# A change to a kernel

A Trainium2 kernel in raw Bass. Each change is traced through the code before it is run; then its result is given, and at the end why.

## The inputs

The reference program's inputs, by name, type and shape:

~~~text
x: float32 [32, 256, 128]
adj: float32 [32, 256, 256]
L0_gnn_epsilon: float32 []
L0_gnn_W1: float32 [128, 512]
L0_gnn_b1: float32 [512]
L0_gnn_rms_weight: float32 [512]
L0_gnn_W2: float32 [512, 128]
L0_gnn_b2: float32 [128]
L0_ffn_W_gat: float32 [128, 16]
L0_ffn_att_src: float32 [4, 4]
L0_ffn_att_dst: float32 [4, 4]
L0_ffn_b_gat: float32 [16]
L0_ffn_ln_gamma: float32 [16]
L0_ffn_ln_beta: float32 [16]
L0_ffn_W1: float32 [4, 128, 256]
L0_ffn_b1: float32 [4, 256]
L0_ffn_W2: float32 [4, 256, 128]
L0_ffn_b2: float32 [4, 128]
L0_ffn_edge_index: int32 [2, 524288]
~~~

## The kernel

This version passes the check below. Parts that the changes do not touch are left out, as marked.

~~~python
from contextlib import ExitStack
import concourse.bass as bass
from concourse import mybir
P = 128
GRAPHS, NODES, D = 32, 256, 128
H = 512
M = GRAPHS * NODES
TILES = M // P
EXPERTS, HEADS, F = 4, 4, 256
HK = HEADS * EXPERTS
EDGES = 524288
ECOLS = EDGES // P
ETILES = ECOLS + TILES
QUARTER = ECOLS // 4
ROW = 2 * HEADS + HK
OWN = M // P
SEG, KEEP1, REAL1, GROUP2, KEEP2, SENT = 128, 56, 24, 4, 56, 320
LIST, WINDOW = 480, 16
BKEYS = P * WINDOW
SEG_B, KEEP_B1, GROUP_B2, KEEP_B2, OWNED = 128, 40, 4, 104, 384
CHUNKS = OWNED // P
BATCH = 16
K_REAL, K_FAR = 2048, 1 << 23
FARCOLS = (ECOLS // SEG) * KEEP1
FB = 14
ACC = HEADS + HK
LN_EPS, RMS_EPS = 1e-5, 1e-6
LOW = -1e30
HC = H // P
FC = EXPERTS * F // P
GROUP, PAIR = 2 * P, 2
ARENA = 8 * OWNED * 2 + OWNED * ROW + 12 * OWNED
GROUPS = M // GROUP
KEPT = GROUPS // 4
EO = EXPERTS * D
BLOCK, SLOTS = 3, 4
BLOCKS = (GROUPS - KEPT) // BLOCK
VECTOR_BLOCKS = BLOCKS - 1
def build(nc, x, adj, eps, W1, b1, rms_w, W2, b2, W_gat, att_src, att_dst, b_gat, ln_g, ln_b,
          We1, be1, We2, be2, edges, out):
    fp32, i32, bf16 = mybir.dt.float32, mybir.dt.int32, mybir.dt.bfloat16
    ALU, ACT, AX = mybir.AluOpType, mybir.ActivationFunctionType, mybir.AxisListType
    ctx = ExitStack()
    with ctx:
        def sb(name, shape, dt=fp32):
            return ctx.enter_context(nc.sbuf_tensor("sb_" + name, shape, dt))
        def pb(name, shape, dt=fp32):
            return ctx.enter_context(nc.psum_tensor("ps_" + name, shape, dt))
        def sem(name):
            return ctx.enter_context(nc.semaphore(name))
        table = nc.dram_tensor("table", [M + 1, ROW], fp32, kind="Internal").ap()
        state = nc.dram_tensor("state", [M + 1, ROW], fp32, kind="Internal").ap()
        ident = sb("ident", [P, P])
# ... lines 54 to 68 left out
        we1 = sb("we1", [P, EXPERTS, F])
        be1_c = sb("be1_c", [P, FC])
        we2 = sb("we2", [P, FC, D])
        be2_r = sb("be2_r", [P, EO])
        xs = sb("xs", [P, TILES, D])
        x2nT = sb("x2nT", [P, M])
        outputs = nc.dram_tensor("outputs", [(GROUPS - KEPT) * P, PAIR * EO], fp32, kind="Internal").ap()
        lists = nc.dram_tensor("lists", [P * LIST, 1], i32, kind="Internal").ap()
        arena = sb("arena", [P, ARENA])
        def region(at):
            def take(shape, dt=fp32):
                n = 1
                for k in shape:
                    n *= k
                words = n if dt in (fp32, i32) else (n + 1) // 2
                t = arena[:, take.at:take.at + words]
                take.at += words
                assert take.at <= ARENA, take.at
                t = t if dt == fp32 else t.bitcast(dt)
                letters = "abcd"[:len(shape)]
                if len(shape) > 1:
                    t = t.rearrange(f"p ({' '.join(letters)}) -> p {' '.join(letters)}",
                                    **{c: k for c, k in zip(letters[1:], shape[1:])})
                return t
            take.at = at
            return take
        src = x2nT[:, 0:ECOLS].bitcast(i32)
        dst = x2nT[:, ECOLS:2 * ECOLS].bitcast(i32)
        take = region(0)
# ... lines 98 to 110 left out
        take = region(shared)
# ... lines 112 to 118 left out
        take = region(keys_at + ECOLS)
# ... lines 120 to 123 left out
        take = region(0)
# ... lines 125 to 129 left out
        idxT = take([OWNED], i32)
        dloT = take([OWNED], bf16)
# ... lines 132 to 134 left out
        bw = take([8, OWNED])
        def parts_in(at):
            return region(at)([CHUNKS, BATCH, 3, ROW], bf16)
        part_words = CHUNKS * BATCH * 3 * ROW // 2
        parts = [parts_in(parts_at), parts_in(parts_at + part_words), parts_in(8 * OWNED)]
        hot_over_terms = region(0)([CHUNKS, OWN, BATCH], bf16)
        take = region(0)
        blev1 = take([BKEYS // SEG_B, KEEP_B1])
        blev2 = take([BKEYS // SEG_B // GROUP_B2 * KEEP_B2 + OWN])
        take = region(0)
        srcs = take([ETILES], i32)
        dsts = take([ETILES], i32)
        take = region(0)
        hh = [take([FC, GROUP]) for _ in range(2)]
        eo = take([2, PAIR, EO])
        assert take.at <= 2 * 8 * OWNED
        eo_back = region(ARENA - SLOTS * BLOCK * PAIR * EO)([SLOTS, BLOCK * PAIR, EO])
        eo_kept = x2nT[:, :].rearrange("p (t c) -> p t c", c=EO)
        iota_lo = sb("iota_lo", [P, P, FB], bf16)
        far_lo = sb("far_lo", [P, FARCOLS], bf16)
        far_hi = sb("far_hi", [P, FARCOLS], bf16)
# ... lines 156 to 170 left out
        var = sb("var", [P, 6])
        root = sb("root", [P, 6])
        nhalf = sb("nhalf", [P, 6])
        newt = sb("newt", [P, 6])
# ... lines 175 to 188 left out
        late = sb("late", [P, 2 * TILES * (ROW + HK)])
# ... lines 190 to 194 left out
        counted = late[:, 2 * FARCOLS:2 * FARCOLS + QUARTER]
        far_i = late[:, FARCOLS:2 * FARCOLS].bitcast(i32)
        bk = late[:, FARCOLS:FARCOLS + BKEYS]
        half_block = P * FB // 2
        hot_lo = [late[:, k * half_block:(k + 1) * half_block].bitcast(bf16).rearrange("p (n c) -> p n c", c=FB) for k in range(2)]
        hot_hi = [late[:, (4 + k) * half_block // 2:(5 + k) * half_block // 2].bitcast(bf16).rearrange("p (n c) -> p n c", c=FB)
                  for k in range(2)]
# ... lines 202 to 213 left out
        bank_T = ps_four[:, 0, :]
        bank_A = ps_four[:, 1, :]
        bank_O = ps_four[:, 2, :]
        bank_S = ps_four[:, 3, :]
# ... lines 218 to 221 left out
        ps_B = bank_O[:, 2 * D:2 * D + 2 * ROW]
        ps_F = bank_O[:, 0:TILES]
        ps_R, ps_X = bank_S[:, 0:NODES], bank_S[:, NODES:2 * NODES]
        halfH = [ps_H[:, k, 2 * j:2 * j + 2, :].rearrange("p a b -> p (a b)") for k in range(2) for j in range(2)]
        sums = [ps_H[:, :, :, :].rearrange("p a b n -> p (a b n)").rearrange("p (g w) -> p g w", g=4), ps_four[:, :, :]]
        banks = [bank_T[:, :], bank_A[:, :]] + halfH + [bank_O[:, :], bank_S[:, :]]
        names = ["valid_ready", "valid_counted", "prep", "sorted_", "sent_ready", "owners_ready", "above_counted", "above_in_psum", "windows_ready", "list_pad", "iotas", "hot_built",
# ... lines 229 to 235 left out
                 "x2nT_in_psum", "x2nT_ready", "tb_in_psum", "tb_ready", "weights", "const_a", "wcat_ready",
                 "state_init", "pool_const", "edges_loaded", "edges_ready", "sorted_over", "idx_ready", "dstf_ready",
                 "eq_ready", "as_in_psum", "mnew_ready", "ee_ready", "vals_ready", "sum_in_psum", "newrow_ready",
                 "setup_chain", "edge_chain", "gate_chain", "comb_chain", "ln1_stats", "ln1_mv", "ln2_stats",
                 "ln2_mv", "ms_ready", "newton", "root_ready", "rb_in_psum", "rb_ready", "gate_newton", "agg_in",
                 "gates_e", "gates_exp", "gates_ready", "hh_in_psum", "hh_ready", "eo_in_psum", "eo_used",
                 "combined", "others_combined", "sum_chain", "gated", "iota_done", "zero_done"]
# ... lines 243 to 249 left out
        eo_stored = [sem(f"eo_stored{p}") for p in range(2)]
# ... lines 251 to 255 left out
        out_g = outputs.rearrange("(g p) c -> g p c", p=P)
        out_b = outputs.rearrange("(b g p) c -> b p g c", g=BLOCK, p=P)
        tab_t = table[0:M, :].rearrange("(g u q) c -> g q u c", u=2, q=P)
        FIRST, LOOP_FROM, LOOP_TO, END = -2, 6, GRAPHS - 2, GRAPHS + 5
        def piped(eng, step):
            for i in range(FIRST, LOOP_FROM):
                step(i, i % 2)
            with eng.Fori(LOOP_FROM // 2, LOOP_TO // 2) as j:
                step(2 * j, 0)
                step(2 * j + 1, 1)
            for i in range(LOOP_TO, END):
                step(i, i % 2)
        def on(i, lag):
            return not isinstance(i, int) or 0 <= i - lag < GRAPHS
        def some(eng, semaphore, value, most=GRAPHS):
            if not isinstance(value, int):
                eng.wait_ge(semaphore, value)
            elif value > 0:
                eng.wait_ge(semaphore, value if most is None else min(value, most))
        def alone(eng):
            eng.wait_ge(s["pool_const"], 2)
        def half(i, p):
            return (i - p) // 2 if isinstance(i, int) else (i - p) >> 1
        def batch_rows(k):
            return rows.rearrange("p (c n) v -> p c n v", c=CHUNKS)[:, :, k * BATCH:(k + 1) * BATCH, :]
# ... lines 281 to 285 left out
        def _(sp):
# ... lines 287 to 291 left out
            for to, of in (
# ... lines 293 to 297 left out
                (we1[:, :, :], We1.rearrange("e d f -> d e f")),
                (be1_c[:, :], be1.rearrange("e (c p) -> p (e c)", p=P)),
                (we2[:, :, :], We2.rearrange("e (c p) d -> p (e c) d", p=P)),
                (be2_r[:, :], be2.rearrange("e d -> (e d)")[None, :].to_broadcast([P, EO])),
                (wcat[:, 2 * HEADS:ROW], W_gat),
                (att_r[:, 0, :], att_src.rearrange("h k -> (h k)")[None, :].to_broadcast([P, HK])),
                (att_r[:, 1, :], att_dst.rearrange("h k -> (h k)")[None, :].to_broadcast([P, HK])),
# ... lines 305 to 307 left out
            ):
                with nc.allow_non_contiguous_dma(reason="small constants"):
                    sp.dma_start(to, of).then_inc(s["weights"], 16)
                n += 1
            assert n == 16
            def step(i, p):
                q = 1 - p
                if on(i, -2):
                    some(sp, x_loaded[p], 16 * half(i + 2, p), None)
                    sp.dma_start(xs[:, bass.ds(2 * (i + 2), 2), :], x_t[bass.ds(i + 2, 1), :, :, :][0]).then_inc(x_loaded[p], 16)
                if on(i, -1):
                    some(sp, s["adjT_in_psum"], i)
                    sp.dma_start(adjs[:, q, :, :], adj_t[bass.ds(i + 1, 1), :, :, :][0]).then_inc(adj_loaded[q], 16)
                if on(i, 5):
                    sp.wait_ge(s["tb_ready"], i - 4)
                    sp.dma_start(tab_t[bass.ds(i - 5, 1), :, :, :][0], tb[:, q, :, :]).then_inc(tb_stored[q], 16)
            piped(sp, step)
            for p in range(2):
                sp.wait_ge(tb_stored[p], 16 * GRAPHS // 2)
            with nc.allow_non_contiguous_dma(reason="four columns of the table"):
                sp.dma_start(a_dst[:, :, :], table[0:M, HEADS:2 * HEADS].rearrange("(t q) c -> q t c", q=P)).then_inc(s["last_loaded"], 16)
            sp.dma_start(last_node[:, :], table[M - 1:M, :].to_broadcast([P, ROW])).then_inc(s["last_loaded"], 16)
            def ostore(g, p):
                sp.wait_ge(s["eo_used"], PAIR * g + PAIR)
                sp.dma_start(out_g[bass.ds(g, 1), :, :][0], eo[:, p, :, :].rearrange("p k c -> p (k c)")).then_inc(eo_stored[p], 16)
            with sp.Fori(0, (GROUPS - KEPT) // 2) as j:
                ostore(2 * j, 0)
                ostore(2 * j + 1, 1)
            sp.wait_ge(s["agg_out"], 8)
            sp.dma_start(agg[OWN:P, :, :], odd[:, :, :]).then_inc(s["odd_moved"], 16)
            sp.wait_ge(s["redo_ready"], 1)
            again = sp.value_load(redo[0:1, 0:1], min_val=0, max_val=1)
# ... lines 340 to 350 left out
            def rstore(g, n, signal):
                sp.dma_start(out_t[bass.ds(g, n), :, :, :].rearrange("g q u d -> q g u d"),
                             xs[:, bass.ds(PAIR * g, PAIR * n), :].rearrange("q (g u) d -> q g u d", g=n)).then_inc(signal, 16)
# ... lines 354 to 415 left out
                def gather(rows, source, column, signal):
                    pool.indirect_dma_start(rows[:, :], None, source, bass.IndirectOffsetOnAxis(ap=idx[:, column:column + 1], axis=0),
                                            bounds_check=last_row, oob_is_err=False).then_inc(signal, 16)
                def edge_tile(t, p):
                    done, indices = pool.to_reg(t + 1), pool.to_reg(2 * t + 2)
                    alone(pool)
                    pool.wait_ge(s["idx_ready"], indices)
                    gather(srow, table, 0, src_in[p])
                    gather(drow, table, 1, dst_in[p])
                    gather(strow, state, 1, state_in[p])
                    alone(pool)
                    pool.wait_ge(s["newrow_ready"], done)
                    pool.indirect_dma_start(state, bass.IndirectOffsetOnAxis(ap=sidx[:, 0:1], axis=0), newrow[:, :], None,
                                            bounds_check=last_row, oob_is_err=False).then_inc(row_stored[p], 16)
# ... lines 430 to 442 left out
        def _(pe):
# ... lines 444 to 514 left out
            nc.tensor.matmul(bank_S[:, 0:P], above[:, :], ident[:, :], start=True, stop=False)
            nc.tensor.matmul(bank_S[:, 0:P], ones[0:1, :], list_base[:, :], start=False, stop=True).then_inc(s["above_in_psum"], 1)
            piped(pe, step)
            for c in range(CHUNKS):
                pe.wait_ge(s["own_ready"], c + 1)
                for k in range(2):
                    last = nc.tensor.transpose(halfH[c][:, k * P:(k + 1) * P], bw[:, k, c * P:(c + 1) * P], ident[:, :])
                last.then_inc(s["idx_in_psum"], 1)
            obank = [bank_T[:, :], bank_A[:, :]]
            pe.wait_ge(s["idx_done"], CHUNKS)
            def experts(g, p, outs):
                def counts(b):
                    pe.wait_ge(s["hot_built"], 4 * g + b + 1)
                    for c in range(FB):
                        last = nc.tensor.matmul(ps_F, hot_lo[b % 2][:, :, c], hot_hi[b % 2][:, :, c],
                                                start=(isinstance(g, int) and g + b + c == 0),
                                                stop=(isinstance(g, int) and g == GROUPS - 1 and b == 3 and c == FB - 1))
                    last.then_inc(s["hot_used"], 1)
                more = not isinstance(g, int) or g < GROUPS
                for k in range(PAIR):
                    if more:
                        for e in (2 * k, 2 * k + 1):
                            some(pe, s["hh_ready"], 4 * g + e - 3, None)
                            for c in range(2):
                                last = nc.tensor.matmul(halfH[e][:, c * GROUP:(c + 1) * GROUP], we1[:, e, c * P:(c + 1) * P],
                                                        x2nT[:, bass.ds(g * GROUP, GROUP)], start=True, stop=True)
                            last.then_inc(s["hh_in_psum"], 1)
                        counts(2 * k)
                    if outs:
                        pe.wait_ge(s["hh_ready"], 4 * g)
                        some(pe, s["eo_used"], 2 * (g - 1) + k - 1, None)
                        for j in range(FC):
                            last = nc.tensor.matmul(obank[k][:, (j // 2) * D:(j // 2 + 1) * D], hh[1 - p][:, j, k * P:(k + 1) * P],
                                                    we2[:, j, :], start=(j % 2 == 0), stop=(j % 2 == 1))
                        last.then_inc(s["eo_in_psum"], 1)
                    if more:
                        counts(2 * k + 1)
            experts(0, 0, False)
            experts(1, 1, True)
            experts(2, 0, True)
            experts(3, 1, True)
            with pe.Fori(2, GROUPS // 2 - 1) as j:
                experts(2 * j, 0, True)
                experts(2 * j + 1, 1, True)
            experts(GROUPS - 2, 0, True)
            experts(GROUPS - 1, 1, True)
            experts(GROUPS, 0, True)
            pe.wait_ge(s["eo_used"], TILES)
            pe.wait_ge(s["far_added"], 1)
            pe.wait_ge(s["diff_ready"], 1)
            nc.tensor.matmul(bank_S[:, 0:1], ones[:, :], count[:, 3:4], start=True, stop=True).then_inc(s["total_in_psum"], 1)
            pe.wait_ge(s["redo_ready"], 1)
            pe.wait_ge(s["rows_in"], 16 * OWNED)
            pe.wait_ge(s["idx_done"], CHUNKS)
            for n in range(2 * HEADS):
                for c in range(CHUNKS):
# ... lines 571 to 593 left out
            with pe.If(again > 0):
                def edge_tile(t, p, j):
                    pe.wait_ge(s["dstf_ready"], t + 1)
                    pe.wait_ge(src_in[p], 16 * j + 16)
                    nc.tensor.matmul(bank_T[:, 0:P], dstf[:, 0:1].to_broadcast([P, P]), ident[:, :], start=True, stop=True)
                    for h in range(HEADS):
                        last = nc.tensor.matmul(halfH[0][:, h * P:(h + 1) * P], srow[:, h:h + 1].to_broadcast([P, P]),
                                                ident[:, :], start=True, stop=True)
                    last.then_inc(s["as_in_psum"], 1)
                    pe.wait_ge(s["vals_ready"], t + 1)
                    nc.tensor.matmul(bank_S[:, 0:ACC], eq[:, :], vals[:, :], start=True, stop=True).then_inc(s["sum_in_psum"], 1)
                with pe.Fori(0, ETILES // 2) as j:
                    edge_tile(2 * j, 0, j)
                    edge_tile(2 * j + 1, 1, j)
        @block.scalar
        def _(act):
# ... lines 610 to 622 left out
            act.wait_ge(s["list_pad"], 1)
            act.dma_start(lists.rearrange("(p c) one -> p (c one)", p=P), sent.bitcast(i32)).then_inc(s["lists_stored"], 16)
            act.wait_ge(s["above_in_psum"], 1)
            nc.scalar.activation(window_at[:, :], bank_S[:, 0:P], ACT.Identity, scale=0.5).then_inc(s["windows_ready"], 1)
            act.wait_ge(s["weights"], 16 * 16)
            act.wait_ge(s["pool_const"], 2)
            def step(i, p):
# ... lines 630 to 636 left out
                if on(i, 0):
                    act.wait_ge(s["aggT_in_psum"], i + 1)
                    some(act, s["h_in_psum"], i - 1)
                    nc.scalar.activation(aggT[:, p, :], ps_A, ACT.Identity).then_inc(s["aggT_ready"], 1)
                if on(i, 2):
                    act.wait_ge(s["rb_in_psum"], i - 1)
                    some(act, s["x2nT_in_psum"], i - 3)
                    some(act, s["u_ready"], i - 2)
                    nc.scalar.activation(rb[:, :], ps_R, ACT.Identity).then_inc(s["rb_ready"], 1)
                if on(i, 4):
                    act.wait_ge(s["x2nT_in_psum"], i - 3)
                    some(act, s["tb_in_psum"], i - 5)
                    nc.scalar.activation(x2nTc[:, p, :], ps_X, ACT.Identity)
                    nc.scalar.activation(x2nT[:, bass.ds((i - 4) * NODES, NODES)], ps_X,
                                         ACT.Identity).then_inc(s["x2nT_ready"], 1)
                if on(i, 2):
                    act.wait_ge(s["u_ready"], i - 1)
                    some(act, s["o_in_psum"], i - 3)
                    for c in range(HC):
                        last = nc.scalar.activation(ss[:, p, c, :], uu[:, p, c, :], ACT.Silu, scale=rms_c[:, c:c + 1])
                    last.then_inc(s["s_ready"], 1)
            piped(act, step)
            def experts(g, p):
                some(act, s["eo_in_psum"], 2 * g - 2, None)
                for e in range(EXPERTS):
                    act.wait_ge(s["hh_in_psum"], 4 * g + e + 1)
                    for c in range(2):
                        last = nc.scalar.activation(hh[p][:, 2 * e + c, :], halfH[e][:, c * GROUP:(c + 1) * GROUP], ACT.Gelu,
                                                    bias=be1_c[:, 2 * e + c:2 * e + c + 1])
                    last.then_inc(s["hh_ready"], 1)
            experts(0, 0)
            experts(1, 1)
            with act.Fori(1, GROUPS // 2) as j:
                experts(2 * j, 0)
                experts(2 * j + 1, 1)
            for n in range(8):
                act.wait_ge(s["terms_in_psum"], n + 1)
                nc.scalar.activation(terms[:, n, :], banks[n][:, 0:OWNED], ACT.Identity).then_inc(s["terms_ready"], 1)
            act.wait_ge(s["exp_in"], 1)
            nc.scalar.activation(terms[:, 0:HEADS, :], terms[:, 0:HEADS, :], ACT.Exp).then_inc(s["exp_done"], 1)
            for k in range(HEADS, 2 * HEADS):
                act.wait_ge(s["back_in_psum"], k + 1)
                nc.scalar.activation(rows[:, :, k], banks[k][:, 0:OWNED], ACT.Identity).then_inc(s["weights_back"], 1)
            for k in range(HEADS):
                nc.scalar.activation(rows[:, :, k], banks[k][:, 0:OWNED], ACT.Identity).then_inc(s["maxima_back"], 1)
            act.wait_ge(s["maxima_back"], HEADS)
            act.wait_ge(s["vals_made"], 1)
            def hi(k):
                if k >= 3:
                    act.wait_ge(s["agg_in_psum"], k - 2)
                nc.scalar.activation(parts[k % 3][:, :, :, 0, :], batch_rows(k), ACT.Identity).then_inc(s["hi_ready"], 1)
            hi(0)
            hi(1)
            for k in range(P // BATCH):
                act.wait_ge(s["rem_ready"], k + 1)
                nc.scalar.activation(parts[k % 3][:, :, :, 1, :], batch_rows(k), ACT.Identity).then_inc(s["mid_ready"], 1)
                if k + 2 < P // BATCH:
                    hi(k + 2)
# ... lines 695 to 717 left out
        def _(dve):
            V = nc.vector
            prep_n = [0]
            def plink(ins):
                prep_n[0] += 1
                ins.then_inc(s["prep"], 1)
                dve.wait_ge(s["prep"], prep_n[0])
# ... lines 725 to 740 left out
            def top(sources, outs, passes):
                for n in range(passes):
                    marks = []
                    for x_, o in zip(sources, outs):
                        V.max(o[:, 8 * n:8 * n + 8], x_).then_inc(s["sorted_"], 1)
                        sorts[0] += 1
                        marks.append(sorts[0])
                    for x_, o, mark in zip(sources, outs, marks):
                        dve.wait_ge(s["sorted_"], mark)
                        V.match_replace(x_, o[:, 8 * n:8 * n + 8], x_, 0.0).then_inc(s["sorted_"], 1)
                        sorts[0] += 1
                    dve.wait_ge(s["sorted_"], sorts[0])
            def take_keys(first, past):
                for g in range(0, ECOLS // SEG, 4):
                    top([keys[:, g + u, :] for u in range(4)], [lev1[:, g + u, first:past] for u in range(4)], (past - first) // 8)
# ... lines 756 to 769 left out
            setup = [0]
            def link1(ins):
                setup[0] += 1
                ins.then_inc(s["setup_chain"], 1)
                dve.wait_ge(s["setup_chain"], setup[0])
            dve.wait_ge(s["weights"], 16 * 16)
            dve.wait_ge(s["pool_const"], 2)
# ... lines 777 to 781 left out
                V.reduce_sum(wcat[:, k * HEADS:(k + 1) * HEADS],
                             watt[:, k, :].rearrange("p (h k) -> p h k", h=HEADS), AX.X).then_inc(s["wcat_ready"], 1)
            link1(V.memset(var[:, :], 1.0))
            def link(name, value, ins):
                ins.then_inc(s[name], 1)
                dve.wait_ge(s[name], value)
            def mean_var(k, n, src, stats, mvs):
                for u in range(2):
                    last = V.bn_stats(stats[:, u, :], src[u])
                last.then_inc(s[f"{k}_stats"], 1)
                alone(dve)
                dve.wait_ge(s[f"{k}_stats"], n)
                for u in range(2):
                    last = V.bn_aggr(mvs[:, u, :], stats[:, u, :])
                last.then_inc(s[f"{k}_mv"], 1)
            def rsqrt(name, v, y, w, scratch, count, fillers=()):
                n, fillers = [0], list(fillers)
                def chain(ins):
                    n[0] += 1
                    ins.then_inc(s[name], 1)
                    if fillers:
                        fillers.pop(0)()
                    dve.wait_ge(s[name], count * NEWTON_LINKS + n[0])
# ... lines 805 to 815 left out
            NEWTON_LINKS = 10
            def tiles(g):
                return [xs[:, bass.ds(2 * g + u, 1), :].squeeze(1) for u in range(2)]
            def step(i, p):
                q = 1 - p
                peeled = isinstance(i, int)
                if on(i, 0):
                    dve.wait_ge(s["adjT_in_psum"], i + 1)
                    if peeled:
                        some(dve, s["aggT_in_psum"], i - 1)
                    V.tensor_tensor(adjT[:, p, :, :].rearrange("p a b -> p (a b)"), bank_T[:, :], epsI[:, :], ALU.add).then_inc(s["adjT_ready"], 1)
                if on(i, -1):
                    if peeled:
# ... lines 829 to 839 left out
                    def table_out():
                        dve.wait_ge(s["tb_in_psum"], i - 4)
                        some(dve, tb_stored[q], 16 * half(i - 5, q), None)
                        V.tensor_copy(tb[:, q, :, :], ps_B.rearrange("p (u c) -> p u c", u=2)).then_inc(s["tb_ready"], 1)
                    fillers.append(table_out)
                if on(i, -2):
                    def load_stats():
                        alone(dve)
                        dve.wait_ge(x_loaded[p], 16 * half(i + 2, p) + 16)
                        V.bn_stats(st[:, 0, :], tiles(i + 2)[0])
                    def aggregate():
                        alone(dve)
                        dve.wait_ge(s["ln1_stats"], i + 3)
                        V.bn_aggr(mv[:, p, 0, :], st[:, 0, :])
                    fillers += [load_stats,
                                lambda: V.bn_stats(st[:, 1, :], tiles(i + 2)[1]).then_inc(s["ln1_stats"], 1)]
# ... lines 856 to 864 left out
                    V.tensor_copy(newt[:, 0:1], var[:, 0:1]).then_inc(s["ms_ready"], 1)
# ... lines 866 to 895 left out
            def slink(ins):
                own_n[0] += 1
                ins.then_inc(s["own_prep"], 1)
                dve.wait_ge(s["own_prep"], own_n[0])
# ... lines 900 to 912 left out
            for c in range(CHUNKS):
# ... lines 914 to 922 left out
                V.tensor_copy(dlo[:, at], bi[:, at])
                V.tensor_tensor(index[:, at], index[:, at].bitcast(i32), tmp[:, at], ALU.add).then_inc(s["own_ready"], 1)
                dve.wait_ge(s["idx_in_psum"], c + 1)
                V.tensor_copy(dloT[:, at], halfH[c][:, P:2 * P])
                V.tensor_copy(idxT[:, at], halfH[c][:, 0:P]).then_inc(s["idx_done"], 1)
            slink(V.tensor_scalar(empty, own, 0.0, None, ALU.is_equal))
            V.reduce_sum(count[:, 0:1], empty, AX.X)
            slink(V.tensor_scalar(nself, self_, -1.0, 1.0, ALU.mult, ALU.add))
# ... lines 931 to 937 left out
            plink(V.tensor_copy(far_lo[:, :], far_i))
            plink(V.tensor_scalar(far_i, k1, 7, None, ALU.logical_shift_right))
            plink(V.tensor_scalar(far_hi[:, :], far_i, -float(K_FAR >> 7), None, ALU.add))
            obank = [bank_T[:, :], bank_A[:, :]]
            def hot_block(b, k):
                if not isinstance(b, int) or b < FARCOLS // FB:
                    some(dve, s["hot_used"], b - 1, None)
                    V.tensor_tensor(hot_lo[k], far_lo[:, bass.ds(b * FB, FB)].unsqueeze(1).to_broadcast([P, P, FB]),
                                    iota_lo[:, :, :], ALU.is_equal)
                    V.tensor_tensor(hot_hi[k], far_hi[:, bass.ds(b * FB, FB)].unsqueeze(1).to_broadcast([P, OWN, FB]),
                                    iota_lo[:, 0:OWN, :], ALU.is_equal).then_inc(s["hot_built"], 1)
            def hots(g):
                for k in range(PAIR):
                    hot_block(4 * g + 2 * k + 2, 0)
                    if not isinstance(g, int) or g > 0:
                        eout(g - 1, k)
                    hot_block(4 * g + 2 * k + 3, 1)
            def eout(g, k):
                dve.wait_ge(s["eo_in_psum"], PAIR * g + k + 1)
                V.tensor_tensor(eout.to(g, k), obank[k], be2_r[:, :], ALU.add).then_inc(s["eo_used"], 1)
            def in_buffer(p):
                return lambda g, k: eo[:, p, k, :]
            def kept(g, k):
                return eo_kept[:, bass.ds(PAIR * (g - GROUPS + KEPT) + k, 1), :].squeeze(1)
            hot_block(0, 0)
            hot_block(1, 1)
            hots(0)
            eout.to = in_buffer(0)
            hots(1)
            eout.to = in_buffer(1)
            hots(2)
            with dve.Fori(1, (GROUPS - KEPT) // 2) as j:
                for p in range(2):
                    dve.wait_ge(eo_stored[p], 16 * j)
                    eout.to = in_buffer(p)
                    hots(2 * j + p + 1)
            eout.to = kept
            with dve.Fori((GROUPS - KEPT) // 2, GROUPS // 2 - 1) as j:
                hots(2 * j + 1)
                hots(2 * j + 2)
            hots(GROUPS - 1)
            eout(GROUPS - 1, 0)
            eout(GROUPS - 1, 1)
            dve.wait_ge(s["hot_used"], 4 * GROUPS)
            V.tensor_copy(far[:, :], ps_F).then_inc(s["far_added"], 1)
            dve.wait_ge(s["far_added"], 1)
            dve.wait_ge(s["valid_counted"], 4)
# ... lines 985 to 987 left out
            slink(V.tensor_tensor(count[:, 3:4], count[:, 3:4], count[:, 2:3], ALU.subtract))
            V.tensor_scalar(count[:, 3:4], count[:, 3:4], float(OWN - OWNED), None, ALU.add).then_inc(s["diff_ready"], 1)
            dve.wait_ge(s["total_in_psum"], 1)
            V.tensor_scalar(redo[:, :], bank_S[:, 0:1], 0.5, None, ALU.is_gt).then_inc(s["redo_ready"], 1)
            far_s, far_h = last_node[:, 0:HEADS], last_node[:, 2 * HEADS:ROW]
            NH = [P, TILES, HEADS]
# ... lines 994 to 1001 left out
            for p in range(2):
                dve.wait_ge(eo_stored[p], 16 * (GROUPS - KEPT) // 2)
            def hots_of(k):
                for c in range(CHUNKS):
                    last = V.tensor_tensor(hot[k % 2][:, c, :, :],
                                           dloT[:, c * P + BATCH * k:c * P + BATCH * (k + 1)].unsqueeze(1).to_broadcast([P, OWN, BATCH]),
                                           iota_batch, ALU.is_equal)
                last.then_inc(s["hots_built"], 1)
            slink(V.tensor_copy(iota_batch, iota_own[:, :].unsqueeze(2).to_broadcast([P, OWN, BATCH])))
            hots_of(0)
            SH = [P, HEADS, OWNED]
            def each(m):
                return m.unsqueeze(1).to_broadcast(SH)
# ... lines 1015 to 1039 left out
            def remainder(k):
                dve.wait_ge(s["hi_ready"], k + 1)
                V.tensor_tensor(batch_rows(k), batch_rows(k), parts[k % 3][:, :, :, 0, :], ALU.subtract).then_inc(s["rem_ready"], 1)
            def lowest(k):
                dve.wait_ge(s["mid_ready"], k + 1)
                V.tensor_tensor(parts[k % 3][:, :, :, 2, :], batch_rows(k), parts[k % 3][:, :, :, 1, :], ALU.subtract).then_inc(s["lo_ready"], 1)
            def take_bank(k):
                dve.wait_ge(s["agg_in_psum"], k + 1)
                by_part = sums[k % 2][0:OWN, :, 0:4 * 3 * ROW].rearrange("p g (t u s v) -> p g t u s v", u=2, s=3, v=ROW)
                tiles_ = slice(BATCH // 2 * k, BATCH // 2 * (k + 1))
                outs = [m[0:OWN, tiles_, :].rearrange("p (g t) v -> p g t v", g=4) for m in (agg, odd)]
                for u, o in enumerate(outs):
                    last = V.reduce_sum(o, by_part[:, :, :, u, :, :].rearrange("p g t s v -> p g t v s"), AX.X)
                last.then_inc(s["agg_out"], 1)
# ... lines 1054 to 1084 left out
            with dve.If(again > 0):
# ... lines 1086 to 1091 left out
                LINKS = 11
                def edge_tile(t, p, j):
                    k = [0]
                    def chain(ins):
                        k[0] += 1
                        ins.then_inc(s["edge_chain"], 1)
                        dve.wait_ge(s["edge_chain"], LINKS * t + k[0])
# ... lines 1099 to 1142 left out
            def glink(ins):
                gates_n[0] += 1
                ins.then_inc(s["gate_chain"], 1)
                dve.wait_ge(s["gate_chain"], gates_n[0])
            def heads(t):
                return t.rearrange("p t (h k) -> p t h k", h=HEADS)
            def over(t, shape, axis):
                return t.unsqueeze(axis).to_broadcast(shape)
# ... lines 1151 to 1202 left out
_INS = ["x", "adj", "L0_gnn_epsilon", "L0_gnn_W1", "L0_gnn_b1", "L0_gnn_rms_weight", "L0_gnn_W2", "L0_gnn_b2",
        "L0_ffn_W_gat", "L0_ffn_att_src", "L0_ffn_att_dst", "L0_ffn_b_gat", "L0_ffn_ln_gamma", "L0_ffn_ln_beta",
        "L0_ffn_W1", "L0_ffn_b1", "L0_ffn_W2", "L0_ffn_b2", "L0_ffn_edge_index"]
def kernel(**inputs):
# ... lines 1207 to 1212 left out
    for name in _INS:
# ... lines 1214 to 1217 left out
        args.append(nc.dram_tensor(f"in_{name}", a.shape, mb.dt.from_np(a.dtype), kind="ExternalInput").ap())
    args.append(nc.dram_tensor("out_x", (GRAPHS, NODES, D), mb.dt.float32, kind="ExternalOutput").ap())
# ... lines 1220 to 1223 left out
~~~

## The check

Each version is built for the chip and then run in the instruction-level simulator with its race detector on. The run must end, and the outputs must be finite and agree with the reference within bounds. A version can fail by a data race, a semaphore race, a deadlock, NaN or inf, wrong values, a read of memory that it has not written, or a refusal by the build. The simulator fills memory that was never written with NaN and refuses most reads of bytes that still belong to an earlier tile.

## Change 1, to the kernel above

~~~diff
--- before.py
+++ after.py
@@ -69,7 +69,9 @@
         we1 = sb("we1", [P, EXPERTS, F])
         be1_c = sb("be1_c", [P, FC])
         we2 = sb("we2", [P, FC, D])
-        be2_r = sb("be2_r", [P, EO])
+        be2_r = sb("be2_r", [1, EO])
+        be2_parts = sb("be2_parts", [1, 3, EO], bf16)
+        ones_row = sb("ones_row", [1, P], bf16)
         xs = sb("xs", [P, TILES, D])
         x2nT = sb("x2nT", [P, M])
         outputs = nc.dram_tensor("outputs", [(GROUPS - KEPT) * P, PAIR * EO], fp32, kind="Internal").ap()
@@ -139,9 +141,6 @@
         parts = [parts_in(parts_at), parts_in(parts_at + part_words), parts_in(8 * OWNED)]
         hot_over_terms = region(0)([CHUNKS, OWN, BATCH], bf16)
         take = region(0)
-        blev1 = take([BKEYS // SEG_B, KEEP_B1])
-        blev2 = take([BKEYS // SEG_B // GROUP_B2 * KEEP_B2 + OWN])
-        take = region(0)
         srcs = take([ETILES], i32)
         dsts = take([ETILES], i32)
         take = region(0)
@@ -195,6 +194,9 @@
         counted = late[:, 2 * FARCOLS:2 * FARCOLS + QUARTER]
         far_i = late[:, FARCOLS:2 * FARCOLS].bitcast(i32)
         bk = late[:, FARCOLS:FARCOLS + BKEYS]
+        sort_at = FARCOLS + BKEYS
+        blev1 = late[:, sort_at:sort_at + BKEYS // SEG_B * KEEP_B1].rearrange("p (g n) -> p g n", n=KEEP_B1)
+        blev2 = late[:, sort_at + BKEYS // SEG_B * KEEP_B1:sort_at + BKEYS // SEG_B * KEEP_B1 + BKEYS // SEG_B // GROUP_B2 * KEEP_B2 + OWN]
         half_block = P * FB // 2
         hot_lo = [late[:, k * half_block:(k + 1) * half_block].bitcast(bf16).rearrange("p (n c) -> p n c", c=FB) for k in range(2)]
         hot_hi = [late[:, (4 + k) * half_block // 2:(5 + k) * half_block // 2].bitcast(bf16).rearrange("p (n c) -> p n c", c=FB)
@@ -222,6 +224,7 @@
         ps_B = bank_O[:, 2 * D:2 * D + 2 * ROW]
         ps_F = bank_O[:, 0:TILES]
         ps_R, ps_X = bank_S[:, 0:NODES], bank_S[:, NODES:2 * NODES]
+        idx_bank = [bank_S[:, 0:2 * P], bank_S[:, 2 * P:4 * P]]
         halfH = [ps_H[:, k, 2 * j:2 * j + 2, :].rearrange("p a b -> p (a b)") for k in range(2) for j in range(2)]
         sums = [ps_H[:, :, :, :].rearrange("p a b n -> p (a b n)").rearrange("p (g w) -> p g w", g=4), ps_four[:, :, :]]
         banks = [bank_T[:, :], bank_A[:, :]] + halfH + [bank_O[:, :], bank_S[:, :]]
@@ -236,7 +239,7 @@
                  "x2nT_in_psum", "x2nT_ready", "tb_in_psum", "tb_ready", "weights", "const_a", "wcat_ready",
                  "state_init", "pool_const", "edges_loaded", "edges_ready", "sorted_over", "idx_ready", "dstf_ready",
                  "eq_ready", "as_in_psum", "mnew_ready", "ee_ready", "vals_ready", "sum_in_psum", "newrow_ready",
-                 "setup_chain", "edge_chain", "gate_chain", "comb_chain", "ln1_stats", "ln1_mv", "ln2_stats",
+                 "setup_chain", "be2_ready", "idx_out", "edge_chain", "gate_chain", "comb_chain", "ln1_stats", "ln1_mv", "ln2_stats",
                  "ln2_mv", "ms_ready", "newton", "root_ready", "rb_in_psum", "rb_ready", "gate_newton", "agg_in",
                  "gates_e", "gates_exp", "gates_ready", "hh_in_psum", "hh_ready", "eo_in_psum", "eo_used",
                  "combined", "others_combined", "sum_chain", "gated", "iota_done", "zero_done"]
@@ -256,6 +259,7 @@
         out_g = outputs.rearrange("(g p) c -> g p c", p=P)
         out_b = outputs.rearrange("(b g p) c -> b p g c", g=BLOCK, p=P)
         tab_t = table[0:M, :].rearrange("(g u q) c -> g q u c", u=2, q=P)
+        IDX_AFTER = ((1, 7, 0), (7, 10, 1), (10, 12, 2), (12, GROUPS // 2, None))
         FIRST, LOOP_FROM, LOOP_TO, END = -2, 6, GRAPHS - 2, GRAPHS + 5
         def piped(eng, step):
             for i in range(FIRST, LOOP_FROM):
@@ -298,7 +302,7 @@
                 (we1[:, :, :], We1.rearrange("e d f -> d e f")),
                 (be1_c[:, :], be1.rearrange("e (c p) -> p (e c)", p=P)),
                 (we2[:, :, :], We2.rearrange("e (c p) d -> p (e c) d", p=P)),
-                (be2_r[:, :], be2.rearrange("e d -> (e d)")[None, :].to_broadcast([P, EO])),
+                (be2_r[:, :], be2.rearrange("e d -> (e d)")[None, :]),
                 (wcat[:, 2 * HEADS:ROW], W_gat),
                 (att_r[:, 0, :], att_src.rearrange("h k -> (h k)")[None, :].to_broadcast([P, HK])),
                 (att_r[:, 1, :], att_dst.rearrange("h k -> (h k)")[None, :].to_broadcast([P, HK])),
@@ -515,21 +519,8 @@
             nc.tensor.matmul(bank_S[:, 0:P], above[:, :], ident[:, :], start=True, stop=False)
             nc.tensor.matmul(bank_S[:, 0:P], ones[0:1, :], list_base[:, :], start=False, stop=True).then_inc(s["above_in_psum"], 1)
             piped(pe, step)
-            for c in range(CHUNKS):
-                pe.wait_ge(s["own_ready"], c + 1)
-                for k in range(2):
-                    last = nc.tensor.transpose(halfH[c][:, k * P:(k + 1) * P], bw[:, k, c * P:(c + 1) * P], ident[:, :])
-                last.then_inc(s["idx_in_psum"], 1)
             obank = [bank_T[:, :], bank_A[:, :]]
-            pe.wait_ge(s["idx_done"], CHUNKS)
             def experts(g, p, outs):
-                def counts(b):
-                    pe.wait_ge(s["hot_built"], 4 * g + b + 1)
-                    for c in range(FB):
-                        last = nc.tensor.matmul(ps_F, hot_lo[b % 2][:, :, c], hot_hi[b % 2][:, :, c],
-                                                start=(isinstance(g, int) and g + b + c == 0),
-                                                stop=(isinstance(g, int) and g == GROUPS - 1 and b == 3 and c == FB - 1))
-                    last.then_inc(s["hot_used"], 1)
                 more = not isinstance(g, int) or g < GROUPS
                 for k in range(PAIR):
                     if more:
@@ -539,26 +530,45 @@
                                 last = nc.tensor.matmul(halfH[e][:, c * GROUP:(c + 1) * GROUP], we1[:, e, c * P:(c + 1) * P],
                                                         x2nT[:, bass.ds(g * GROUP, GROUP)], start=True, stop=True)
                             last.then_inc(s["hh_in_psum"], 1)
-                        counts(2 * k)
                     if outs:
                         pe.wait_ge(s["hh_ready"], 4 * g)
                         some(pe, s["eo_used"], 2 * (g - 1) + k - 1, None)
+                        for part in range(3):
+                            nc.tensor.matmul(obank[k], ones_row[:, :], be2_parts[:, part, :], start=(part == 0), stop=False)
                         for j in range(FC):
                             last = nc.tensor.matmul(obank[k][:, (j // 2) * D:(j // 2 + 1) * D], hh[1 - p][:, j, k * P:(k + 1) * P],
-                                                    we2[:, j, :], start=(j % 2 == 0), stop=(j % 2 == 1))
+                                                    we2[:, j, :], start=False, stop=(j == FC - 1))
                         last.then_inc(s["eo_in_psum"], 1)
-                    if more:
-                        counts(2 * k + 1)
+            def chunk_idx(c):
+                pe.wait_ge(s["own_ready"], c + 1)
+                if c >= 2:
+                    pe.wait_ge(s["idx_done"], c - 1)
+                for k in range(2):
+                    last = nc.tensor.transpose(idx_bank[c % 2][:, k * P:(k + 1) * P], bw[:, k, c * P:(c + 1) * P], ident[:, :])
+                last.then_inc(s["idx_in_psum"], 1)
+            pe.wait_ge(s["be2_ready"], 1)
             experts(0, 0, False)
             experts(1, 1, True)
-            experts(2, 0, True)
-            experts(3, 1, True)
-            with pe.Fori(2, GROUPS // 2 - 1) as j:
-                experts(2 * j, 0, True)
-                experts(2 * j + 1, 1, True)
-            experts(GROUPS - 2, 0, True)
-            experts(GROUPS - 1, 1, True)
+            for first, past, c in IDX_AFTER:
+                with pe.Fori(first, past) as j:
+                    experts(2 * j, 0, True)
+                    experts(2 * j + 1, 1, True)
+                if c is not None:
+                    chunk_idx(c)
             experts(GROUPS, 0, True)
+            def counts(b, k, first, end):
+                pe.wait_ge(s["hot_built"], b + 1)
+                for c in range(FB):
+                    last = nc.tensor.matmul(ps_F, hot_lo[k][:, :, c], hot_hi[k][:, :, c],
+                                            start=(first and c == 0), stop=(end and c == FB - 1))
+                last.then_inc(s["hot_used"], 1)
+            counts(0, 0, True, False)
+            counts(1, 1, False, False)
+            with pe.Fori(1, FARCOLS // FB // 2 - 1) as j:
+                counts(2 * j, 0, False, False)
+                counts(2 * j + 1, 1, False, False)
+            counts(FARCOLS // FB - 2, 0, False, False)
+            counts(FARCOLS // FB - 1, 1, False, True)
             pe.wait_ge(s["eo_used"], TILES)
             pe.wait_ge(s["far_added"], 1)
             pe.wait_ge(s["diff_ready"], 1)
@@ -656,7 +666,15 @@
                         last = nc.scalar.activation(ss[:, p, c, :], uu[:, p, c, :], ACT.Silu, scale=rms_c[:, c:c + 1])
                     last.then_inc(s["s_ready"], 1)
             piped(act, step)
-            def experts(g, p):
+            obank = [bank_T[:, :], bank_A[:, :]]
+            def evacuate(g, k, to):
+                act.wait_ge(s["eo_in_psum"], PAIR * g + k + 1)
+                nc.scalar.activation(to(g, k), obank[k], ACT.Identity).then_inc(s["eo_used"], 1)
+            def in_buffer(p):
+                return lambda g, k: eo[:, p, k, :]
+            def kept(g, k):
+                return eo_kept[:, bass.ds(PAIR * (g - GROUPS + KEPT) + k, 1), :].squeeze(1)
+            def experts(g, p, to):
                 some(act, s["eo_in_psum"], 2 * g - 2, None)
                 for e in range(EXPERTS):
                     act.wait_ge(s["hh_in_psum"], 4 * g + e + 1)
@@ -664,11 +682,21 @@
                         last = nc.scalar.activation(hh[p][:, 2 * e + c, :], halfH[e][:, c * GROUP:(c + 1) * GROUP], ACT.Gelu,
                                                     bias=be1_c[:, 2 * e + c:2 * e + c + 1])
                     last.then_inc(s["hh_ready"], 1)
-            experts(0, 0)
-            experts(1, 1)
-            with act.Fori(1, GROUPS // 2) as j:
-                experts(2 * j, 0)
-                experts(2 * j + 1, 1)
+                    if to and e % 2:
+                        evacuate(g - 1, e // 2, to)
+            experts(0, 0, None)
+            experts(1, 1, in_buffer(0))
+            experts(2, 0, in_buffer(1))
+            with act.Fori(1, (GROUPS - KEPT) // 2) as j:
+                for p in range(2):
+                    act.wait_ge(eo_stored[p], 16 * j)
+                    experts(2 * j + p + 1, 1 - p, in_buffer(p))
+            with act.Fori((GROUPS - KEPT) // 2, GROUPS // 2 - 1) as j:
+                experts(2 * j + 1, 1, kept)
+                experts(2 * j + 2, 0, kept)
+            experts(GROUPS - 1, 1, kept)
+            evacuate(GROUPS - 1, 0, kept)
+            evacuate(GROUPS - 1, 1, kept)
             for n in range(8):
                 act.wait_ge(s["terms_in_psum"], n + 1)
                 nc.scalar.activation(terms[:, n, :], banks[n][:, 0:OWNED], ACT.Identity).then_inc(s["terms_ready"], 1)
@@ -782,6 +810,12 @@
                 V.reduce_sum(wcat[:, k * HEADS:(k + 1) * HEADS],
                              watt[:, k, :].rearrange("p (h k) -> p h k", h=HEADS), AX.X).then_inc(s["wcat_ready"], 1)
             link1(V.memset(var[:, :], 1.0))
+            V.memset(ones_row[:, :], 1.0)
+            for k in range(3):
+                link1(V.tensor_copy(be2_parts[:, k, :], be2_r[:, :]))
+                if k < 2:
+                    link1(V.tensor_tensor(be2_r[:, :], be2_r[:, :], be2_parts[:, k, :], ALU.subtract))
+            V.tensor_copy(newt[:, 0:1], var[:, 0:1]).then_inc(s["be2_ready"], 1)
             def link(name, value, ins):
                 ins.then_inc(s[name], 1)
                 dve.wait_ge(s[name], value)
@@ -923,8 +957,8 @@
                 V.tensor_copy(dlo[:, at], bi[:, at])
                 V.tensor_tensor(index[:, at], index[:, at].bitcast(i32), tmp[:, at], ALU.add).then_inc(s["own_ready"], 1)
                 dve.wait_ge(s["idx_in_psum"], c + 1)
-                V.tensor_copy(dloT[:, at], halfH[c][:, P:2 * P])
-                V.tensor_copy(idxT[:, at], halfH[c][:, 0:P]).then_inc(s["idx_done"], 1)
+                V.tensor_copy(dloT[:, at], idx_bank[c % 2][:, P:2 * P])
+                V.tensor_copy(idxT[:, at], idx_bank[c % 2][:, 0:P]).then_inc(s["idx_done"], 1)
             slink(V.tensor_scalar(empty, own, 0.0, None, ALU.is_equal))
             V.reduce_sum(count[:, 0:1], empty, AX.X)
             slink(V.tensor_scalar(nself, self_, -1.0, 1.0, ALU.mult, ALU.add))
@@ -938,47 +972,18 @@
             plink(V.tensor_copy(far_lo[:, :], far_i))
             plink(V.tensor_scalar(far_i, k1, 7, None, ALU.logical_shift_right))
             plink(V.tensor_scalar(far_hi[:, :], far_i, -float(K_FAR >> 7), None, ALU.add))
-            obank = [bank_T[:, :], bank_A[:, :]]
             def hot_block(b, k):
-                if not isinstance(b, int) or b < FARCOLS // FB:
-                    some(dve, s["hot_used"], b - 1, None)
-                    V.tensor_tensor(hot_lo[k], far_lo[:, bass.ds(b * FB, FB)].unsqueeze(1).to_broadcast([P, P, FB]),
-                                    iota_lo[:, :, :], ALU.is_equal)
-                    V.tensor_tensor(hot_hi[k], far_hi[:, bass.ds(b * FB, FB)].unsqueeze(1).to_broadcast([P, OWN, FB]),
-                                    iota_lo[:, 0:OWN, :], ALU.is_equal).then_inc(s["hot_built"], 1)
-            def hots(g):
-                for k in range(PAIR):
-                    hot_block(4 * g + 2 * k + 2, 0)
-                    if not isinstance(g, int) or g > 0:
-                        eout(g - 1, k)
-                    hot_block(4 * g + 2 * k + 3, 1)
-            def eout(g, k):
-                dve.wait_ge(s["eo_in_psum"], PAIR * g + k + 1)
-                V.tensor_tensor(eout.to(g, k), obank[k], be2_r[:, :], ALU.add).then_inc(s["eo_used"], 1)
-            def in_buffer(p):
-                return lambda g, k: eo[:, p, k, :]
-            def kept(g, k):
-                return eo_kept[:, bass.ds(PAIR * (g - GROUPS + KEPT) + k, 1), :].squeeze(1)
+                some(dve, s["hot_used"], b - 1, None)
+                V.tensor_tensor(hot_lo[k], far_lo[:, bass.ds(b * FB, FB)].unsqueeze(1).to_broadcast([P, P, FB]),
+                                iota_lo[:, :, :], ALU.is_equal)
+                V.tensor_tensor(hot_hi[k], far_hi[:, bass.ds(b * FB, FB)].unsqueeze(1).to_broadcast([P, OWN, FB]),
+                                iota_lo[:, 0:OWN, :], ALU.is_equal).then_inc(s["hot_built"], 1)
             hot_block(0, 0)
             hot_block(1, 1)
-            hots(0)
-            eout.to = in_buffer(0)
-            hots(1)
-            eout.to = in_buffer(1)
-            hots(2)
-            with dve.Fori(1, (GROUPS - KEPT) // 2) as j:
-                for p in range(2):
-                    dve.wait_ge(eo_stored[p], 16 * j)
-                    eout.to = in_buffer(p)
-                    hots(2 * j + p + 1)
-            eout.to = kept
-            with dve.Fori((GROUPS - KEPT) // 2, GROUPS // 2 - 1) as j:
-                hots(2 * j + 1)
-                hots(2 * j + 2)
-            hots(GROUPS - 1)
-            eout(GROUPS - 1, 0)
-            eout(GROUPS - 1, 1)
-            dve.wait_ge(s["hot_used"], 4 * GROUPS)
+            with dve.Fori(1, FARCOLS // FB // 2) as j:
+                hot_block(2 * j, 0)
+                hot_block(2 * j + 1, 1)
+            dve.wait_ge(s["hot_used"], FARCOLS // FB)
             V.tensor_copy(far[:, :], ps_F).then_inc(s["far_added"], 1)
             dve.wait_ge(s["far_added"], 1)
             dve.wait_ge(s["valid_counted"], 4)
~~~

### Trace

1. Inventory, in diff order.
- `be2_r` becomes [1, 512]; `be2_parts` [1, 3, 512] bf16 and `ones_row` [1, 128] bf16 are new.
- `blev1` and `blev2` leave arena word 0 for `late`.
- `idx_bank` is two halves of `bank_S`; semaphores `be2_ready` and `idx_out` are new, as is `IDX_AFTER`.
- The be2 DMA loads one row.
- PE: the index transposes move inside the expert loop, the bias becomes three matmuls, and the counts move behind the experts.
- ACT: evacuates `obank` into `eo` or `eo_kept`.
- DVE: splits be2, reads `idx_bank`, and loses `eout`; the hot blocks become one loop.

2. Constants. GROUPS = 32, KEPT = 8, TILES = 64, OWN = 64, FARCOLS = 32*56 = 1792, and FARCOLS // FB = 128 = the old 4*GROUPS. `IDX_AFTER` gives j = 1..6, 7..9, 10..11, 12..15, so g = 2..31. With the static 0 and 1 and the final 32, every group occurs once.

3. `late` holds 2*64*(24+16) = 5120 words. `sort_at` = 1792+2048 = 3840; `blev1` takes 16*40 = 640 words to 4480; `blev2` takes 4*104+64 = 480 to 4960. It fits. Does it meet `counted`, 3584..4608? Yes, in words. But `bk`, 1792..3840, already shares 3584..3840 with `counted`, so the writes of `bk` must follow the counting instructions, and the sort into `blev1` needs `bk` complete. That places `blev1` later still. `hot_lo` is 0..1792 and `hot_hi` 1792..2688, clear of 3840. Other names in `late` are left out.

4. Early start of the experts: `pe.wait_ge(s["idx_done"], CHUNKS)` is gone, so ACT writes `hh` (arena 0..4096) and `eo` (4096..6144) while DVE still sorts the owned keys. What did the old wait protect? `blev1`/`blev2` at arena 0, now moved away. `bw` comes from `region(0)` behind other takes, some of them left out. The ARENA formula, 16*OWNED + 24*OWNED + 12*OWNED, together with `assert take.at <= 2 * 8 * OWNED`, suggests that `bw` lies above 6144. `k1` has its declaration left out; the old code already let ACT write `hh[0]` words 0..1024 before `k1` was read, so `k1` is not there. Whether `sent` or `tb` lies low is also left out. This stays a residual risk.

5. PSUM left by `piped`. The removed `own_ready` wait also ordered DVE's last PSUM reads before the expert matmuls. ps_H results feed `s_ready`, then the o matmul, then the x2nT transposes and the table matmul, all on PE. The PE waits in step are left out. The last DVE read without a printed PE successor is `ps_B` in `bank_O`. `bank_O` is next written by `counts`, behind `hot_built`, which DVE raises later in its own FIFO. That closes. `bank_T` and the `ps_A` columns of `bank_A` are handed over by `adjT_ready` and `aggT_ready`, long before.

6. `idx_bank` halves share one bank: can `chunk_idx(1)` write columns 256..511 while DVE reads columns 0..255? PE waits `own_ready` >= 2. DVE raises 2 in trip c=1, after both copies of trip 0 in its FIFO. For c=2, `own_ready` >= 3 and `idx_done` >= 1 hold. No write meets a read. ACT's last reads of ps_X and ps_R precede `hh_ready`, which PE waited for. Later `bank_S[:, 0:1]` waits `diff_ready`, behind DVE's copies.

7. Deadlock around the chunks. After g = 13 PE waits `own_ready` 1. Nothing printed in the own phase needs the experts. DVE then waits `idx_in_psum` 1, which PE supplies. After g = 19 it is `own_ready` 2, after g = 23 it is 3. DVE's hot blocks 0 and 1 run freely; block 2 waits `hot_used` 1, which comes after experts(32). No expert wait depends on those blocks, so the delay is not a cycle.

8. Expert handshake. g=1, k=0: PE waits `hh_ready` 1 and 2, writes halfH[0], halfH[1], then waits `hh_ready` 4 (group 0) and produces eo 1. ACT at group 1 does e=0 and e=1, then waits `eo_in_psum` 1, which is available. PE's e=2, 3 wait for 3 and 4, already met. Its k=1 output needs no ACT step of group 1. At g=16, k=0 `eo_used` >= 29: 2*14+0+1 = 29 is evacuate(14, 0), the previous user of `obank[0]`. At g=32 the waits are 61 and 62, met by evacuate(30, 0) and (30, 1) in experts(31). ACT's `eo_in_psum` >= 2g-2 frees group g-2 from `hh[p]`. No cycle.

9. Buffers. ACT loop j = 1..11: g = 2j+p+1 uses `hh[1-p]`, which is g mod 2; it evacuates 2j+p into `eo[p]` after `eo_stored[p]` >= 16j, i.e. j stores. j=11 ends with group 23. The kept loop j = 12..14 evacuates 24..29, then 30 and 31 follow. Total `eo_used` = 64. SP waits 2g+2 per store, 24 stores.

10. Kept writes land in `x2nT`. evacuate(24, 0) writes columns 0..511, read by PE for groups 0 and 1. evacuate(30, 1) writes tile 13, columns of groups 26 and 27. evacuate(31, 1) writes columns 7680..8191 of groups 30 and 31, after ACT waited `hh_in_psum` 128. Ordered. Later readers of `eo_kept` sit behind `total_in_psum`, which PE issues after `eo_used` 64.

11. Bias matmul: K = 1, lhsT [1, 128] bf16, rhs [1, 512] bf16, output [128, 512] fp32, exactly one bank. Do the flags hold? Part 0 has start=True, clears the bank and sets all bits; parts 1 and 2 add; the fp32 matmuls with start=False add in their 128-column slices, j//2 = 0..3. The skill page "PSUM — Partial Sum Buffer" says that a matmul without `first_mm` adds where the bit is set and that on hardware `last_mm` has no effect, so on a chip one stop at j = 7 suffices. ACT waits for the last matmul, and matmuls complete in order.

12. be2 split: copy, subtract, copy, subtract, copy, each behind `link1`; three bf16 parts hold about 24 bits. `ones_row` is set before these in DVE's FIFO. `be2_ready` comes after them, and PE waits 1. `newt` reads `var`, already linked. `be2_r` arrives under `weights` 256, awaited before. Does any left-out line use `be2_r` as 128 rows? Not visible; `eout` was its printed user.

13. Counts. PE: b = 0, 1, then j = 1..62 (2..125), then 126 and 127. DVE: 0, 1, then j = 1..63 to 127. Block b reuses slot b%2 after `hot_used` b-1, which is block b-2 consumed. start occurs only at b=0, c=0; nothing else starts in `bank_O` meanwhile. `far` waits 128.

14. After the experts: DVE no longer waits `eo_in_psum`, but `hot_used` 128 follows experts(32) on PE, so `hh` is free; `eo_stored` waits stay for `eo`. ACT's `terms` follow its evacuations, and PE's `banks[0]`/`banks[1]` writes follow `eo_used` 64.

15. Space: growth is 3072+256 bytes per partition; the total cannot be formed. Two more semaphores, one unused; the total is not visible either.

16. Weighing: the riskiest new access is ACT's early `hh`/`eo` write over arena 0..6144 beside DVE's sort; moving `blev1` and `blev2` to `late[:, sort_at:...]` closes the visible overlap. Second is the shared bank of `idx_bank`, closed by `pe.wait_ge(s["own_ready"], c + 1)`. No fault follows from the printed lines. The forecast is a pass, with a race through an unseen arena tenant as the main alternative.

Verdict before the run: it passes the check (chance of passing: 77 in 100).

### Result

The version failed with a data race.

~~~text
RaceCondition: Single-core race (core 0)
WRITE(sb_newt) without proper synchronization with prior op WRITE(sb_newt) which is DVE instruction #436, but this WRITE is only synchronized with DVE instructions through #435.
Prior Instruction I-4635 : DVE TensorCopy wait:S[setup_chain]>=11 out=[dt.float32@sb_newt_set:[[6, 128], [1, 1]]] in=[dt.float32@sb_var_set:[[6, 128], [1, 1]]]  update:S[be2_ready]++1
Current Instruction I-4636 : DVE TensorCopy out=[dt.float32@sb_newt_set:[[6, 128], [1, 1]]] in=[dt.float32@sb_var_set:[[6, 128], [1, 1]]]  update:S[ms_ready]++1
~~~

## Trying a fix

The message names two DVE copies from `var` into the same column of `newt`. The prior one, I-4635, is DVE instruction #436 and raises `be2_ready`; the current one, I-4636, raises `ms_ready`, synchronized only through #435. The wait for `setup_chain` >= 11 on I-4635 covers the last `link1` copy into `be2_parts`. After #436 only PE waits for `be2_ready`, so DVE may begin the first `ms_ready` copy while #436 still writes. Step 12 checked the read of `var` and missed this second write of `newt`. The added signalling copy set it off. DVE must wait for that copy before reusing `newt`; one wait directly behind it covers all later DVE users. The other new DVE writes, `ones_row`, `be2_parts` and `be2_r`, are linked or written once.

~~~diff
--- before.py
+++ after.py
@@ -817,4 +817,5 @@
                     link1(V.tensor_tensor(be2_r[:, :], be2_r[:, :], be2_parts[:, k, :], ALU.subtract))
             V.tensor_copy(newt[:, 0:1], var[:, 0:1]).then_inc(s["be2_ready"], 1)
+            dve.wait_ge(s["be2_ready"], 1)
             def link(name, value, ins):
                 ins.then_inc(s[name], 1)
~~~

`be2_ready` is raised once, by the copy itself, so a DVE wait for 1 completes #436 before I-4636 writes `newt`. The wait depends only on earlier DVE work, adds no cycle and takes no memory or semaphore. The race stopped the run early, so a later fault may have been hidden: an unseen arena tenant under the earlier `hh` and `eo` writes, or the bias accumulation across four column slices. A pass remains more likely. Chance of passing: 66 in 100.

The patched version failed with a data race.

~~~text
RaceCondition: Single-core race (core 0)
WRITE(sb_arena) without proper synchronization with prior op READ(sb_arena) that updates lists_stored to 16, but this WRITE only waited on lists_stored >= 0. The prior op is SDMA packets on HWDGE queue of Activation (qActDynamicHW) engines 0,1,2,3,4,5,6,7,8,9,10,11,12,13,14,15 (#0 on engine 0).
Prior Instruction I-3158 : ACT DMACopy wait:S[list_pad]>=1 out=[dt.int32@lists_set:[[480, 128], [1, 480]]] in=[dt.int32@sb_arena_set:[[19968, 128], [1, 480]]] queue=qActDynamicHW mode=Copy oob_is_err=True cce_op=AluOpType.bypass single_packet=False ant_dge_precooked=True  update:S[lists_stored]+=16
Current Instruction I-3418 : ACT Activation wait:S[hh_in_psum]>=1 out=[dt.float32@sb_arena_set:[[19968, 128], [1, 256]]] in=[dt.float32@ps_H_set:[[2048, 128], [1, 256]], dt.float32@sb_be1_c_set:[[8, 128], [1, 1]], 1, 0] func=ActivationFunctionType.Gelu 
~~~

### A second try, on top of the first

The `newt` race no longer stops the run; a fault that it hid now shows, in the area step 4 left as residual risk. I-3158 is ACT's DMA of `sent` into `lists`; its packets read 480 arena columns and raise `lists_stored` to 16. I-3418 is an expert Gelu writing 256 arena columns of `hh`, with `lists_stored` waited only to 0. Issuing both from ACT does not order the DMA's read before the write. Formerly PE's `idx_done` wait held the experts back; the owned-key work likely depended on the stored lists. Removing that wait exposed the race. ACT must wait for 16 itself before its first expert write, which covers every later `hh` and `eo` write and keeps the experts early.

~~~diff
--- before.py
+++ after.py
@@ -685,4 +685,5 @@
                     if to and e % 2:
                         evacuate(g - 1, e // 2, to)
+            act.wait_ge(s["lists_stored"], 16)
             experts(0, 0, None)
             experts(1, 1, in_buffer(0))
~~~

The full count of 16 means that the `lists` DMA has read its source, so the Gelu writes follow it. That DMA was issued before `piped` and needs nothing from the experts, so the wait closes no cycle. The remaining risk is another left-out arena tenant that the owned-key sort still reads, or the simulator's handling of the bias accumulation. With both uncertain, a pass is somewhat more likely than a failure. Chance of passing: 66 in 100.

The patched version passed the check.

The last run confirms that both waits together satisfy the check; the patched version was not run on a chip. Each wait cures its fault for the check. The change stays whole; what is given up is any start of `hh` before the `lists` DMA has ended. Raising `be2_ready` on the last `be2_parts` copy would make the `newt` copy needless. That the owned-key work depended on the stored lists rests on left-out lines.

## Why change 1 failed

The first rule comes from the first message: for the check, DVE's queue order alone does not order two writes of the same bytes; a semaphore wait or an explicit drain must cover the earlier one. Before the change, the copy that raises `be2_ready` did not exist, so the pair did not either.

The second rule is that of a DMA source. The issuing engine goes on while the packets still read, so an engine may overwrite the bytes only once it knows that the reads have ended, as a wait for the full completion count shows. The Trainium skill's page "DMA: Bandwidth & Descriptors" says that only the full 16 means that the transfer has ended on all its engines. Before the change, the experts started after `pe.wait_ge(s["idx_done"], CHUNKS)`, which likely followed the use of the stored lists.

On the chip the `newt` pair is likely harmless: both copies put the same 1.0, from `memset(var[:, :], 1.0)`, into the same column, so either landing order leaves the same bytes. The DMA was issued before `piped(act, step)`, and the expert writes come after all of ACT's steps there.

On a chip. Only the checker objects to this; by the code and the pages no harm to the result on a chip follows (not run).

The trace in hindsight. Step 12 stopped short at a true sentence: "`newt` reads `var`, already linked." It checked the input of the added copy and not its output. The second writer of that column stands in the printed kernel, outside the diff's hunks, in DVE's step. Step 1 also left the new write out of its inventory.

Step 4 named `sent` as a possible low tenant of the arena but did not follow its reader. ACT's `act.dma_start(lists.rearrange("(p c) one -> p (c one)", p=P), sent.bitcast(i32))` raises `lists_stored`, and no printed ACT line of the failing version waits for it before `experts(0, 0, None)`. The address of `sent` and some of ACT's lines are left out, so the printed lines gave a reason to doubt but did not settle it.

Step 16's "No fault follows from the printed lines" was false: both writes of `newt` are printed, and no printed DVE line waits on `be2_ready`. Its main alternative, a race through an unseen arena tenant, was not the first race reported but was the second.

To carry over. When a copy is added only to carry a semaphore increment, look up every other access to its output and check that the engine which next reads or writes there first waits on that increment or on that of a later compute instruction of the copying engine, or, if it is the copying engine itself, drains explicitly. A wait on a third engine does not cover it unless the writing engine waits in turn on something that follows that wait. When a wait is removed so that work starts earlier, list the DMAs and the instructions of all engines, its own included, that read or write the bytes which that work writes, and check that each is still ordered before it, directly, through a chain of waits or by an explicit drain.
